# A change to a kernel

A Trainium2 kernel in raw Bass. Each change is traced through the code before it is run; then its result is given, and at the end why.

## The inputs

From the reference program:

~~~python
kernel_name = 'mk_seq_preln_d1_jaxref_r8_eccf03'
_drawn_inputs = setup_inputs
def setup_inputs(seed: int=0):
    np.random.seed(seed)
    _w = jnp.asarray
    def _L0_attn_setup():
        import jax, jax.numpy as jnp
        import numpy as np
        BATCH, SEQ, HIDDEN = (2, 512, 512)
        HEADS, HEAD_DIM, BLOCK = (32, 128, 32)
        LAYER_IDX, N_LAYERS = (1, 32)
        EPS = 1e-05
        def _decays():
            base = 1.0 / 2.0 ** (8.0 / HEADS)
            exponent = jnp.arange(HEADS, dtype=jnp.float32) + 1.0
            factor = 1.0 - LAYER_IDX / (N_LAYERS - 1 + 1e-05) + 1e-05
            slope = (base ** exponent * factor)[:, None, None]
            r = jnp.arange(BLOCK, dtype=jnp.float32) + 1.0
            q_decay = jnp.exp(-slope * r[:, None])
            k_decay = jnp.exp(-slope * (BLOCK - r)[:, None])
            diff = r[:, None] - r[None, :]
            diag = slope[None] * diff[None, None]
            diag = jnp.where(diag >= 0, -diag, -jnp.inf)
            diag_decay = jnp.exp(diag)
            block_decay = jnp.exp(-slope * BLOCK)
            return (q_decay, k_decay, diag_decay, block_decay)
        key = jax.random.key(seed)
        ks = jax.random.split(key, 5)
        s = 0.02
        return {'hidden_states': jax.random.normal(ks[0], (BATCH, SEQ, HIDDEN), jnp.float32), 'qkv_w': jax.random.normal(ks[1], (3 * HEADS * HEAD_DIM, HIDDEN), jnp.float32) * s, 'out_w': jax.random.normal(ks[2], (HIDDEN, HEADS * HEAD_DIM), jnp.float32) * s, 'gate_w': jax.random.normal(ks[3], (HEADS * HEAD_DIM, HIDDEN), jnp.float32) * s, 'norm_w': jnp.ones((HEADS * HEAD_DIM,), jnp.float32)}
    _L0_attn_in = _L0_attn_setup()
    def _L0_ffn_setup():
        import jax, jax.numpy as jnp
        import numpy as np
        TOP_K = 2
        key = jax.random.key(seed)
        k0, k1, k2 = jax.random.split(key, 3)
        B, S, D, H, E = (4, 256, 512, 512, 8)
        sc = 1.0 / np.sqrt(D).astype(np.float32)
        x = jax.random.normal(k0, (B, S, D), dtype=jnp.float32)
        W_gate = jax.random.normal(k1, (D, E), dtype=jnp.float32) * sc
        b_gate = jnp.zeros((E,), dtype=jnp.float32)
        W_e = jax.random.normal(k2, (E, D, H), dtype=jnp.float32) * sc
        b_e = jnp.zeros((E, H), dtype=jnp.float32)
        return {'x': x, 'W_gate': W_gate, 'b_gate': b_gate, 'W_e': W_e, 'b_e': b_e}
    _L0_ffn_in = _L0_ffn_setup()
    _d = {'L0_attn_hidden_states': _L0_attn_in['hidden_states'], 'L0_attn_qkv_w': _L0_attn_in['qkv_w'], 'L0_attn_out_w': _L0_attn_in['out_w'], 'L0_attn_gate_w': _L0_attn_in['gate_w'], 'L0_attn_norm_w': _L0_attn_in['norm_w'], 'L0_ffn_W_gate': _L0_ffn_in['W_gate'], 'L0_ffn_b_gate': _L0_ffn_in['b_gate'], 'L0_ffn_W_e': _L0_ffn_in['W_e'], 'L0_ffn_b_e': _L0_ffn_in['b_e']}
    _x0 = _d['L0_attn_hidden_states']
    _d['L0_attn_hidden_states'] = jax.random.normal(jax.random.fold_in(jax.random.key(seed), 1), (1, 1024, 512), dtype=_x0.dtype)
    del _x0
    return _d
def setup_inputs(seed=0):
    import zlib
    import numpy as np
    out = dict(_drawn_inputs(seed))
    spreads = {'L0_attn_norm_w': (1.0, 0.2), 'L0_ffn_b_gate': (0.0, 0.1), 'L0_ffn_b_e': (0.0, 0.1)}
    factors = {}
    for name, (base, spread) in spreads.items():
        noise = np.random.default_rng([zlib.crc32(name.encode()), seed]).standard_normal(out[name].shape)
        drawn = base * np.exp(spread * noise) if base else spread * noise
        out[name] = jnp.asarray(drawn.astype(out[name].dtype))
    for name, factor in factors.items():
        out[name] = (out[name] * factor).astype(out[name].dtype)
    return out
~~~

## The kernel

This version passes the check below. Parts that the changes do not touch are left out, as marked.

~~~python
from contextlib import ExitStack
import numpy as np
import concourse.bass as bass
from concourse import mybir
from concourse.alu_op_type import AluOpType as ALU
F32 = mybir.dt.float32
F32R = mybir.dt.float32r
BF16 = mybir.dt.bfloat16
I32 = mybir.dt.int32
ACT = mybir.ActivationFunctionType
AX_X = mybir.AxisListType.X
P = 128
TOKENS, HID = 1024, 512
HEADS, HD = 32, 128
EXPERTS, TOP_K = 8, 2
EPS = 1e-5
TILES = TOKENS // P
HC = HID // P
HALF = TOKENS // 2
WCOLS = 3 * HD + 2 * HD
V0 = 3 * HD
BANKS = 6
ORDER = [("q", 0), ("k", 0), ("q", 1), ("k", 1), ("g", 0), ("g", 1)]
BY_HALF = [("q", 0), ("k", 0), ("g", 0), ("q", 1), ("k", 1), ("g", 1)]
COL = {"q": 0, "k": HD, "g": 2 * HD}
PIECES = BANKS * HC // TILES
MASK, QD, KD, BD, NW = 0, HD, 2 * HD, 2 * HD + 1, 2 * HD + 2
CCOLS = 2 * HD + 3
KVN = TILES - 1
G2 = 2
LAST = HEADS + 1
FIRST = 4
ROW = HID + 4
IDC = HID
SLOT_TILES = (TOP_K * TOKENS + EXPERTS * (P - 1)) // P
AREA = TOKENS
DUMMY = EXPERTS * AREA // P
AHEAD = 7
DUMMIES = SLOT_TILES - TOP_K * TOKENS // P
TRI = 0
KTH = TRI + EXPERTS * EXPERTS
FULL = KTH + TOP_K
SLOT = FULL + EXPERTS
ENDS = SLOT + SLOT_TILES
BASE = ENDS + EXPERTS * EXPERTS
IDS = BASE + EXPERTS
SPARE = IDS + TILES
TURNS = 3
LEAD = SPARE + TURNS
LEADS = (SLOT_TILES + TURNS - 1) // TURNS * TURNS
UPPER = LEAD + LEADS
RCOLS = UPPER + P
LANE = TURNS * P
class Phase:
    def __init__(self, base, reg=None):
        self.base, self.reg, self.half = base, reg, base % 2
    def times(self, n, plus=0):
# ... lines 58 to 70 left out
def layer(nc, x, weights, experts, head_consts, w_gate, b_gate, b_exp, route_consts, out):
    with ExitStack() as ctx:
        def sb(name, shape, dt=F32):
            return ctx.enter_context(nc.sbuf_tensor(name, shape, dt))
        def here():
            return (nc.sbuf_base + 31) // 32 * 32
        def over(name, shape, place, dt=F32):
            return nc.alloc_sbuf_tensor_at(name, shape, dt, offset=place)
        def psum(name):
            return ctx.enter_context(nc.psum_tensor(name, [P, 512], F32))
        def sem(name):
            return ctx.enter_context(nc.semaphore(name))
        early = here()
        xh = sb("xh", [P, HC, TOKENS], F32R)
        xl = sb("xl", [P, HC, TOKENS], F32R)
        wh1, wl1 = (sb(n, [P, HC, WCOLS], F32R) for n in ("wh1", "wl1"))
        qT0, kT0, gT0, qdT0 = (sb(n, [P, TOKENS]) for n in ("qT0", "kT0", "gT0", "qdT0"))
        raw0 = sb("raw0", [P, HC, WCOLS])
        raw1 = sb("raw1", [P, HC, WCOLS])
        at_last = here() - 8 * HD
        qT1, kT1, gT1, qdT1 = (sb(n, [P, TOKENS]) for n in ("qT1", "kT1", "gT1", "qdT1"))
        v = sb("v", [P, TILES, 2 * HD])
        wh0, wl0 = (sb(n, [P, HC, WCOLS], F32R) for n in ("wh0", "wl0"))
        gh = [sb(f"gh{j}", [P, TOKENS], F32R) for j in range(2)]
        gl0 = sb("gl0", [P, TOKENS], F32R)
        at_gl = here()
        gl1 = sb("gl1", [P, TOKENS], F32R)
        gl = [gl0, gl1]
        raw, wh, wl = [raw0, raw1], [wh0, wh1], [wl0, wl1]
        qT, kT, gT, qdT = [qT0, qT1], [kT0, kT1], [gT0, gT1], [qdT0, qdT1]
        xs = sb("xs", [P, TILES, HID])
        at_rows = here()
        yacc = sb("yacc", [P, TILES, ROW])
        cst = [sb(f"cst{j}", [P, CCOLS]) for j in range(2)]
        kn_sb = sb("kn", [P, HD])
        pm_sb = sb("pm", [P, P])
        kv = [sb(f"kv{j}", [P, HD]) for j in range(2)]
        at_sq = here()
        sq = [sb(f"sq{j}", [P, HALF]) for j in range(2)]
        at_gt = here()
        gt = [sb(f"gt{j}", [P, HALF]) for j in range(2)]
        at_sqacc = here()
        sqacc = sb("sqacc", [P, TOKENS])
        ident = sb("ident", [P, P])
        ones = sb("ones", [P, 2])
        stats = sb("stats", [P, TILES, 6])
        mv = sb("mv", [P, TILES, 2])
        var = sb("var", [P, TILES])
        root = sb("root", [P, TILES])
        inv = sb("inv", [P, TILES])
        tmp = sb("tmp", [P, TILES])
        rstd = sb("rstd", [P, TILES])
        rs = sb("rs", [P, TILES])
        negm = sb("negm", [P, TILES])
        blank = sb("blank", [P, ROW])
        at_piece = here()
        piece = sb("piece", [P, HID])
        at_piece_hi = here()
        piece_hi = sb("piece_hi", [P, HID], F32R)
        piece_lo = over("piece_lo", [P, HID], at_piece, F32R)
        wg = sb("wg", [P, HC, EXPERTS])
        bg = sb("bg", [P, EXPERTS])
        rc = sb("rc", [P, RCOLS])
        upper = sb("upper", [P, P], BF16)
        every = sb("every", [P, P], BF16)
        base = sb("base", [P, EXPERTS], BF16)
        sel = sb("sel", [P, TILES, EXPERTS], BF16)
        lg = sb("lg", [P, 2, EXPERTS])
        more = over("more", [P, 2, EXPERTS, EXPERTS], at_piece)
        rank = sb("rank", [P, 2, EXPERTS])
        pick = sb("pick", [P, 2, TOP_K, EXPERTS])
        slots = sb("slots", [P, TILES, TOP_K], I32)
        full = sb("full", [P, EXPERTS, EXPERTS])
        count = sb("count", [P, EXPERTS])
        ends = sb("ends", [P, EXPERTS])
        past = over("past", [P, SLOT_TILES, EXPERTS], at_gt)
        which = sb("which", [P, SLOT_TILES])
        start = sb("start", [P, SLOT_TILES])
        slot_expert = sb("slot_expert", [P, SLOT_TILES], I32)
# ... lines 150 to 155 stand in the diff
        be = over("be", [P, EXPERTS, HID], early)
        we = over("we", [P, EXPERTS, 2, HC * HID], early + 4 * EXPERTS * HID, F32R)
        kv_last = [over(f"kv_last{j}", [P, HD], at_last + 4 * HD * j) for j in range(2)]
        xT = [over("xT0", [P, HC, P], at_sq), over("xT1", [P, HC, P], at_gt)]
        gxh = [over("gxh0", [P, HC, P], at_gl, F32R), over("gxh1", [P, HC, P], at_piece_hi, F32R)]
        gxl = [over("gxl0", [P, HC, P], at_gl + 4 * HC * P, F32R), over("gxl1", [P, HC, P], at_piece, F32R)]
        given = [over(f"given{k}", [P, TILES, HID], early + 4 * EXPERTS * HID + 4 * k * TILES * HID) for k in range(TOP_K)]
        rows = [over(f"rows{j}", [P, ROW], at_rows + 4 * (HID + 8) * j) for j in range(AHEAD)]
        z = gt
        relu = sq + [over(f"relu{j}", [P, HID], at_sqacc + 4 * HID * j) for j in range(2)]
        ps_proj = [psum(f"ps_proj{j}") for j in range(2)]
        ps_vo = psum("ps_vo")
        ps_t = psum("ps_t")
        ps_s = psum("ps_s")
        ps_kv = psum("ps_kv")
        ps_o = [psum(f"ps_o{j}") for j in range(2)]
        ps_out = [ps_vo, ps_proj[0], ps_proj[1], ps_kv]
        ps_x = [ps_o[0], ps_o[1], ps_kv, ps_s]
        ps_lg = [ps_proj[1], ps_proj[1], ps_proj[1], ps_vo]
        slots_at = nc.dram_tensor("slots_at", (DUMMY + DUMMIES, P, ROW), F32).ap()
        pieces_at = [nc.dram_tensor(n, (HEADS, P, HID), F32).ap() for n in ("pieces_hi", "pieces_lo")]
        slot_rows = slots_at.rearrange("n p c -> (n p) c")
        lanes = nc.dram_tensor("lanes", (LANE + TOP_K * TOKENS, HID), F32).ap()
        x_in = [sem(f"x_in{t}") for t in range(TILES)]
        raw_in = [sem(f"raw_in{j}") for j in range(2)]
        cst_in = [sem(f"cst_in{j}") for j in range(2)]
# ... lines 182 to 225 left out
        x2_ready = sem("x2_ready")
# ... lines 227 to 230 left out
        xT_ready = sem("xT_ready")
        logit_done = sem("logit_done")
        sel_ready = sem("sel_ready")
        place_done = sem("place_done")
        slot_ready = sem("slot_ready")
        scattered = sem("scattered")
        total_done = sem("total_done")
        plan_ready = sem("plan_ready")
        rows_in = [sem(f"rows_in{j}") for j in range(AHEAD)]
        gt_turned = sem("gt_turned")
        gxh_ready = sem("gxh_ready")
        gxl_ready = sem("gxl_ready")
        f_done = sem("f_done")
        z_ready = sem("z_ready")
        relu_ready = sem("relu_ready")
# ... lines 246 to 251 stand in the diff
        sum_ready = sem("sum_ready")
        step = sem("step")
        block = ctx.enter_context(nc.Block())
        G1 = TILES // 2
        GROUPS = TILES // G2
        GA, GB = HEADS - 2, HEADS - 1
        OLD = (HEADS // 2 - 2) * TILES
        PAIRED = OLD + TILES
        SEQ = [(h, s) for k in range(2) for h in (GA, GB) for s in range(k * G1, (k + 1) * G1)]
        SEQ_KV = [(h, s) for h, s in SEQ if s < KVN]
        PRE = 2
        LATE = 6
        ps_y = [ps_proj[0], ps_proj[1], ps_proj[0], ps_proj[1], ps_vo, ps_proj[0], ps_t, ps_kv]
        def chunk(h, s):
            return TILES * GA + SEQ.index((h, s))
# ... lines 267 to 275 left out
        def _(sp):
# ... lines 277 to 282 left out
            sp.dma_start(bg[:, :], b_gate.broadcast_to([P, EXPERTS])).then_inc(small_in, 16)
# ... lines 284 to 286 left out
            for k in range(DUMMIES):
                sp.dma_start(slots_at[DUMMY + k], blank[:, :]).then_inc(blanked, 16)
            def phase(g):
                attend, project, goes_out, before = g.flags()
                j = g.half
                if project:
# ... lines 293 to 300 left out
                    for k in range(2):
                        sp.dma_start(slots_at[g.times(2, k)], blank[:, :]).then_inc(blanked, 16)
# ... lines 303 to 314 left out
                return we[:, e, k, :].bitcast(F32).rearrange("p (c h) -> p c h", c=HC), pieces_at[k][HC * e:HC * (e + 1)].rearrange("c p h -> p c h")
            def expert(e):
                for k in range(2):
                    sp.dma_start(*weight(k, e)).then_inc(we_in[e], 16)
            sp.wait_ge(proj_done, BANKS * HEADS)
            sp.wait_ge(piece_sent, 32 * HEADS)
            sp.dma_start(be[:, :, :].rearrange("p e h -> p (e h)"),
                         b_exp.broadcast_to([P, EXPERTS * HID])).then_inc(be_in, 16)
            expert(0)
            sp.wait_ge(y_done, PAIRED)
            expert(1)
            sp.wait_ge(o_done, half(GA, 1) + 1)
            sp.wait_ge(gt_ready, half(GA, 1) + 1)
            expert(2)
            expert(3)
            sp.wait_ge(o_done, 2 * HEADS)
# ... lines 331 to 345 stand in the diff
            for n in range(AHEAD, SLOT_TILES):
                if n == AHEAD + 5:
                    for e in range(LATE, EXPERTS):
                        sp.wait_ge(we_in[e], 32)
                        sp.sem_inc(at_hand, 1)
                at = nc.sync.value_load(slot_tile[0:1, n:n + 1], min_val=0, max_val=DUMMY + DUMMIES - 1)
                sp.wait_ge(gt_turned, n - AHEAD + 1)
                sp.wait_ge(goes_ready, n - AHEAD + 1)
                sp.dma_start(rows[n % AHEAD][:, :], slots_at[at]).then_inc(rows_in[n % AHEAD], 16)
            sp.wait_ge(order_ready, 2)
            firsts = [nc.sync.value_load(first_lane[0:1, j:j + 1], min_val=16 * 2, max_val=16 * landed(SLOT_TILES - 1))
                      for j in range(TURNS)]
            for j in range(TURNS):
                sp.wait_ge(f_added[j], firsts[j])
            for k in range(2):
# ... lines 361 to 363 left out
            for n in range(SLOT_TILES - TURNS, SLOT_TILES):
# ... lines 365 to 372 left out
        def _(pool):
            nc.gpsimd.memset(ident[:, :], 0.0).then_inc(ident_made, 1)
            pool.wait_ge(ident_made, 1)
            nc.gpsimd.affine_select(out=ident[:, :], in_=ident[:, :], compare_op=ALU.not_equal, fill=1.0,
# ... lines 377 to 379 left out
            nc.gpsimd.memset(blank[:, :], 0.0).then_inc(blank_made, 1)
            for c in range(HC):
                pool.wait_ge(w_hi[0], c + 1)
                nc.gpsimd.tensor_tensor(wl[0][:, c, :], raw[0][:, c, :], wh[0][:, c, :].bitcast(F32),
                                        ALU.subtract).then_inc(w_lo[0], 1)
# ... lines 385 to 393 left out
            def add_squares(g, head, k):
# ... lines 395 to 397 left out
                nc.gpsimd.tensor_tensor(sqacc[:, cols], sqacc[:, cols], sq[k][:, :], ALU.add).then_inc(sq_added, 1)
            def phase(g):
# ... lines 400 to 403 left out
                if project:
                    pool.wait_ge(cst_in[j], g.pair(16, 16))
                    for k in range(2):
                        pool.wait_ge(proj_ready, g.times(BANKS, 2 * k + 1))
                        cols = slice(k * HALF, (k + 1) * HALF)
                        nc.gpsimd.tensor_tensor(
                            qdT[j][:, cols].rearrange("p (c i) -> p c i", i=P),
                            qT[j][:, cols].rearrange("p (c i) -> p c i", i=P),
                            cst[j][:, QD:QD + P].unsqueeze(1).broadcast_to([P, HALF // P, P]),
                            ALU.mult).then_inc(qd_ready, 1)
                if attend:
                    add_squares(g, -1, 0)
                if project:
                    pool.wait_ge(piece_hi_ready, g.times(1, 1))
                    nc.gpsimd.tensor_tensor(piece_lo[:, :], piece[:, :], piece_hi[:, :].bitcast(F32),
                                            ALU.subtract).then_inc(piece_lo_ready, 1)
# ... lines 420 to 425 left out
            def last_squares(h, k):
# ... lines 427 to 429 left out
                nc.gpsimd.tensor_tensor(sqacc[:, cols], sqacc[:, cols], sq[k][:, :], ALU.add).then_inc(sq_added, 1)
            def last_decayed(k):
                pool.wait_ge(proj_ready, bank("q", k))
                cols = slice(k * HALF, (k + 1) * HALF)
                nc.gpsimd.tensor_tensor(
                    qdT[1][:, cols].rearrange("p (c i) -> p c i", i=P),
                    qT[1][:, cols].rearrange("p (c i) -> p c i", i=P),
                    cst[1][:, QD:QD + P].unsqueeze(1).broadcast_to([P, HALF // P, P]),
                    ALU.mult).then_inc(qd_ready, 1)
            last_squares(GA - 1, 1)
            pool.wait_ge(cst_in[1], 16 * HEADS // 2)
            last_decayed(0)
            pool.wait_ge(piece_hi_ready, HEADS)
            nc.gpsimd.tensor_tensor(piece_lo[:, :], piece[:, :], piece_hi[:, :].bitcast(F32),
                                    ALU.subtract).then_inc(piece_lo_ready, 1)
            last_squares(GA, 0)
            last_decayed(1)
            last_squares(GB, 0)
            last_squares(GA, 1)
            last_squares(GB, 1)
            pool.wait_ge(ids_made, 1)
            pool.wait_ge(blanked, 16 * (DUMMY + DUMMIES))
            for t in range(TILES):
                pool.wait_ge(xn_ready, TILES + t + 1)
                pool.wait_ge(slot_ready, 2 * (t // G2 + 1))
                for k in range(TOP_K):
                    nc.gpsimd.indirect_dma_start(
                        slot_rows, bass.IndirectOffsetOnAxis(ap=slots[:, t, k:k + 1], axis=0),
                        yacc[:, t, :], None).then_inc(scattered, 16)
            def give_rows(n):
                if n >= TURNS:
                    pool.wait_ge(f_added[n % TURNS], 16 * landed(n - TURNS))
                pool.wait_ge(goes_ready, n + 1)
                pool.wait_ge(relu_ready, n + 1)
                nc.gpsimd.indirect_dma_start(
                    lanes, bass.IndirectOffsetOnAxis(ap=goes_to[:, n:n + 1], axis=0),
                    relu[n % 4][:, :], None).then_inc(f_added[n % TURNS], 16)
            for n in range(SLOT_TILES):
                give_rows(n)
        @block.scalar
        def _(act):
            def roots(cols, count):
                act.wait_ge(var_ready, count)
                nc.scalar.activation(root[:, cols], var[:, cols], ACT.Sqrt).then_inc(root_ready, 1)
            def x_hi(n):
                t = n % TILES
                act.wait_ge(xt_done, n + 1)
# ... lines 477 to 481 left out
            def phase(g):
# ... lines 483 to 494 left out
                for s in range(TILES):
                    if attend:
                        if s == 0:
                            act.wait_ge(cst_in[prev], g.pair(16, 16 * j))
                        if s < KVN:
                            act.wait_ge(t_done, g.times(KVN, s + 1 - KVN))
                            nc.scalar.activation(kn_sb[:, :], ps_t[:, 0:HD], ACT.Copy,
# ... lines 502 to 520 left out
                    if project:
                        for b, (what, th) in enumerate(ORDER):
# ... lines 523 to 536 left out
                    if s % 2 == 0:
                        if s == 0:
# ... lines 539 to 541 left out
                            elif before:
# ... lines 543 to 565 left out
            def keys(h, s):
# ... lines 567 to 569 left out
                nc.scalar.activation(kn_sb[:, :], ps_t[:, 0:HD], ACT.Copy,
# ... lines 571 to 592 left out
            def x2_norm(m):
                act.wait_ge(norm_ready, m + 1)
                for t in range(m * G2, (m + 1) * G2):
                    nc.scalar.activation(yacc[:, t, 0:HID], xs[:, t, :], ACT.Identity, bias=negm[:, t:t + 1],
# ... lines 597 to 664 left out
            def weigh(n):
# ... lines 666 to 668 left out
                nc.scalar.activation(relu[n % 4][:, :], z[n % 2][:, :], ACT.Relu,
                                     scale=1.0 / TOP_K).then_inc(relu_ready, 1)
            gathered_hi(0)
            for n in range(SLOT_TILES):
                if n + 1 < SLOT_TILES:
# ... lines 674 to 676 left out
            weigh(SLOT_TILES - 1)
        @block.vector
        def _(dve):
            links = [0]
            def link(ins):
                links[0] += 1
                ins.then_inc(step, 1)
                dve.wait_ge(step, links[0])
            def inverse_root(cols, count, dst, times=1.0):
                dve.wait_ge(root_ready, count)
                link(nc.vector.reciprocal(inv[:, cols], root[:, cols]))
                link(nc.vector.tensor_tensor(tmp[:, cols], inv[:, cols], inv[:, cols], ALU.mult))
                link(nc.vector.scalar_tensor_tensor(tmp[:, cols], tmp[:, cols], -0.5 * times, var[:, cols],
                                                    ALU.mult, ALU.mult))
                return nc.vector.scalar_tensor_tensor(dst[:, cols], tmp[:, cols], 1.5 * times, inv[:, cols],
                                                      ALU.add, ALU.mult)
            def norm_stats(t):
                link(nc.vector.bn_stats(stats[:, t, :], xs[:, t, :]))
                link(nc.vector.bn_aggr(mv[:, t, :], stats[:, t, :]))
            def variances(cols):
                nc.vector.tensor_scalar(var[:, cols], mv[:, cols, 1], EPS, None, ALU.add).then_inc(var_ready, 1)
            def normalise(cols, count):
                link(inverse_root(cols, count, rstd))
                for t in range(cols.start, cols.stop):
                    nc.vector.tensor_scalar(yacc[:, t, 0:HID], xs[:, t, :], mv[:, t, 0:1], rstd[:, t:t + 1],
                                            ALU.subtract, ALU.mult).then_inc(xn_ready, 1)
            def x_lo(n):
# ... lines 704 to 706 left out
                nc.vector.tensor_tensor(xl[:, :, cols], ps_x[n % G1][:, :].rearrange("p (c i) -> p c i", i=P),
                                        xh[:, :, cols].bitcast(F32), ALU.subtract).then_inc(xl_ready, 1)
            def w_lo_chunk(j, c, count, cols=WCOLS):
                dve.wait_ge(w_hi[j], count)
                nc.vector.tensor_tensor(wl[j][:, c, 0:cols], raw[j][:, c, 0:cols],
                                        wh[j][:, c, 0:cols].bitcast(F32), ALU.subtract).then_inc(w_lo[j], 1)
            def phase(g):
# ... lines 714 to 716 left out
                def gated(head, k):
# ... lines 718 to 720 left out
                    nc.vector.scalar_tensor_tensor(gt[k][:, :], gT[m][:, k * HALF:(k + 1) * HALF], 1.0,
                                                   ps_o[k][:, :], ALU.add, ALU.mult).then_inc(gt_ready, 1)
                def gated_lo(head, k):
# ... lines 724 to 726 left out
                    nc.vector.scalar_tensor_tensor(gl[m][:, cols], gt[k][:, :], cst[m][:, NW:NW + 1],
                                                   gh[m][:, cols].bitcast(F32),
                                                   ALU.mult, ALU.subtract).then_inc(gl_ready, 1)
                def add_y(t):
# ... lines 731 to 733 left out
                    nc.vector.tensor_tensor(yacc[:, t, 0:HID], yacc[:, t, 0:HID], ps_vo[:, :], ALU.add).then_inc(y_added, 1)
                for s in range(TILES):
                    if attend:
# ... lines 737 to 739 left out
                        nc.vector.tensor_tensor(pm_sb[:, :], ps_s[:, 0:P], cst[prev][:, MASK:MASK + P],
                                                ALU.mult).then_inc(pm_ready, 1)
# ... lines 742 to 751 left out
                    if attend and s < KVN:
# ... lines 753 to 755 left out
                        else:
                            dve.wait_ge(kv_ready, g.times(KVN, s - KVN))
                            nc.vector.scalar_tensor_tensor(kv[(s + 1) % 2][:, :], kv[s % 2][:, :],
                                                           cst[prev][:, BD:BD + 1], ps_kv[:, 0:HD],
                                                           ALU.mult, ALU.add).then_inc(kv_ready, 1)
# ... lines 761 to 788 left out
            def weighted(h, s):
# ... lines 790 to 792 left out
                nc.vector.tensor_tensor(pm_sb[:, :], ps_s[:, 0:P], cst[h - GA][:, MASK:MASK + P],
                                        ALU.mult).then_inc(pm_ready, 1)
            def state(h, s):
# ... lines 796 to 799 left out
                else:
                    dve.wait_ge(kv_ready, chunk_kv(h, s - 1) + 1)
                    nc.vector.scalar_tensor_tensor(held[(s + 1) % 2][:, :], held[s % 2][:, :],
                                                   cst[h - GA][:, BD:BD + 1], ps_kv[:, 0:HD],
                                                   ALU.mult, ALU.add).then_inc(kv_ready, 1)
            def last_gated(h, k):
# ... lines 806 to 808 left out
                nc.vector.scalar_tensor_tensor(gt[k][:, :], gT[m][:, k * HALF:(k + 1) * HALF], 1.0,
                                               ps_o[k][:, :], ALU.add, ALU.mult).then_inc(gt_ready, 1)
            def last_gated_lo(h, k):
# ... lines 812 to 814 left out
                nc.vector.scalar_tensor_tensor(gl[m][:, cols], gt[k][:, :], cst[m][:, NW:NW + 1],
                                               gh[m][:, cols].bitcast(F32),
                                               ALU.mult, ALU.subtract).then_inc(gl_ready, 1)
            def add_old(t):
                dve.wait_ge(y_done, OLD + t + 1)
                nc.vector.tensor_tensor(yacc[:, t, 0:HID], yacc[:, t, 0:HID], ps_vo[:, :], ALU.add).then_inc(y_added, 1)
            def rms(k):
                cols = slice(k * G1, (k + 1) * G1)
                dve.wait_ge(rms_done, k + 1)
                nc.vector.tensor_scalar(var[:, cols], ps_o[k][:, 0:2 * G1:2], 1.0 / (HEADS * HD), EPS,
                                        ALU.mult, ALU.add).then_inc(var_ready, 1)
                inverse_root(cols, PRE + 1 + 3 * k, rs, 0.5).then_inc(rs_ready, 1)
            def add_new(t):
                dve.wait_ge(y_last, t + 1)
                nc.vector.tensor_tensor(yacc[:, t, 0:HID], yacc[:, t, 0:HID], ps_y[t][:, :], ALU.add).then_inc(y_taken, 1)
            def x2(t):
                dve.wait_ge(rs_ready, t // G1 + 1)
                if t < G1:
                    dve.wait_ge(y_taken, t + 1)
                    total = yacc[:, t, 0:HID]
# ... lines 835 to 837 left out
                nc.vector.scalar_tensor_tensor(xs[:, t, :], total, rs[:, t:t + 1], xs[:, t, :],
                                               ALU.mult, ALU.add).then_inc(x2_ready, 1)
                dve.wait_ge(x2_ready, t + 1)
# ... lines 841 to 843 left out
            def group_norm(m):
                cols = slice(m * G2, (m + 1) * G2)
                link(inverse_root(cols, PRE + 2 + m + (m >= 2), rstd))
                nc.vector.scalar_tensor_tensor(negm[:, cols], mv[:, cols, 0], -1.0, rstd[:, cols],
                                               ALU.mult, ALU.mult).then_inc(norm_ready, 1)
            def choose(m):
# ... lines 850 to 853 left out
                link(nc.vector.tensor_tensor(lg[:, :, :], ps_lg[m][:, 0:G2 * EXPERTS].rearrange("p (t e) -> p t e", t=G2),
                                             bg[:, :].unsqueeze(1).broadcast_to([P, G2, EXPERTS]), ALU.add))
                other = lg[:, :, :].unsqueeze(2).broadcast_to(grid)
                own = lg[:, :, :].unsqueeze(3).broadcast_to(grid)
                lower = rc[:, TRI:TRI + EXPERTS * EXPERTS].rearrange("p (a b) -> p a b", a=EXPERTS)
                link(nc.vector.tensor_tensor(more[:, :, :, :], other, own, ALU.subtract))
                link(nc.vector.tensor_tensor(more[:, :, :, :], more[:, :, :, :],
                                             lower.unsqueeze(1).broadcast_to(grid), ALU.is_ge))
                link(nc.vector.tensor_reduce(rank[:, :, :], more[:, :, :, :], AX_X, ALU.add))
                nc.vector.tensor_scalar(sel[:, m * G2:(m + 1) * G2, :], rank[:, :, :], TOP_K - 0.5, None,
                                        ALU.is_lt).then_inc(sel_ready, 1)
                pairs = [P, G2, TOP_K, EXPERTS]
                kth = rc[:, KTH:KTH + TOP_K].unsqueeze(1).unsqueeze(3).broadcast_to(pairs)
                link(nc.vector.tensor_tensor(pick[:, :, :, :], rank[:, :, :].unsqueeze(2).broadcast_to(pairs), kth,
                                             ALU.is_equal))
            def place(m):
                pairs = [P, G2, TOP_K, EXPERTS]
                dve.wait_ge(place_done, G2 * (m + 1))
                spot = ps_s[:, 0:G2 * EXPERTS].rearrange("p (t e) -> p t e", t=G2).unsqueeze(2).broadcast_to(pairs)
                link(nc.vector.tensor_tensor(pick[:, :, :, :], pick[:, :, :, :], spot, ALU.mult))
                with nc.allow_low_precision(reason="sums of one whole number below 2 ** 13 and zeros"):
                    nc.vector.tensor_reduce(slots[:, m * G2:(m + 1) * G2, :], pick[:, :, :, :], AX_X,
                                            ALU.add).then_inc(slot_ready, 1)
                dve.wait_ge(slot_ready, 2 * m + 1)
                dve.wait_ge(ids_made, 1)
                nc.vector.tensor_tensor(yacc[:, m * G2:(m + 1) * G2, IDC + 1], slots[:, m * G2:(m + 1) * G2, 0],
                                        slots[:, m * G2:(m + 1) * G2, 1], ALU.max).then_inc(slot_ready, 1)
            def plan():
                grid = [P, EXPERTS, EXPERTS]
                dve.wait_ge(total_done, 1)
                link(nc.vector.tensor_tensor(full[:, :, :], ps_proj[0][:, 0:EXPERTS].unsqueeze(2).broadcast_to(grid),
                                             rc[:, FULL:FULL + EXPERTS].unsqueeze(1).broadcast_to(grid), ALU.is_gt))
                link(nc.vector.tensor_reduce(count[:, :], full[:, :, :], AX_X, ALU.add))
# ... lines 887 to 907 stand in the diff
                                            ALU.add).then_inc(order_ready, 1)
            def gathered_lo(n):
                dve.wait_ge(gxh_ready, n + 1)
                if n >= 2:
                    dve.wait_ge(f_done, n - 1)
                nc.vector.tensor_tensor(gxl[n % 2][:, :, :], ps_o[n % 2][:, :].rearrange("p (c i) -> p c i", i=P),
                                        gxh[n % 2][:, :, :].bitcast(F32), ALU.subtract).then_inc(gxl_ready, 1)
                if n == 0:
                    dve.wait_ge(order_ready, 2)
                link(nc.vector.tensor_scalar(lower[:, n:n + 1], rows[n % AHEAD][:, IDC + 1:IDC + 2], edge[:, n:n + 1],
                                             float(TOKENS), ALU.is_ge, ALU.mult))
                nc.vector.scalar_tensor_tensor(goes_to[:, n:n + 1], rows[n % AHEAD][:, IDC:IDC + 1],
                                               rc[:, SPARE + n % TURNS:SPARE + n % TURNS + 1],
                                               lower[:, n:n + 1], ALU.max, ALU.add).then_inc(goes_ready, 1)
            def add_bias(n):
                e = nc.vector.value_load(slot_expert[0:1, n:n + 1], min_val=0, max_val=EXPERTS - 1)
# ... lines 924 to 926 left out
                nc.vector.tensor_tensor(z[n % 2][:, :], ps_out[n % 4][:, :], be[:, e, :], ALU.add).then_inc(z_ready, 1)
# ... lines 928 to 949 left out
            nc.vector.tensor_tensor(wl[0][:, :, V0:], raw[0][:, :, V0:], wh[0][:, :, V0:].bitcast(F32),
                                    ALU.subtract).then_inc(w_lo[0], 1)
# ... lines 952 to 991 left out
            choose(0)
            rms(1)
            x2(4)
            place(0)
            x2(5)
            group_var(2)
            x2(6)
            group_norm(2)
            choose(1)
            x2(7)
            group_var(3)
            place(1)
            group_norm(3)
            choose(2)
            place(2)
# ... lines 1007 to 1013 stand in the diff
                if n >= 1:
                    add_bias(n - 1)
                if n + 1 < SLOT_TILES:
                    gathered_lo(n + 1)
            add_bias(SLOT_TILES - 1)
            dve.wait_ge(first_in, 2 * 16)
            for t in range(TILES):
                nc.vector.tensor_tensor(xs[:, t, :], xs[:, t, :], given[0][:, t, :], ALU.add).then_inc(first_added, 1)
            for t in range(TILES):
                dve.wait_ge(first_added, t + 1)
                dve.wait_ge(second_in[t], 16)
                nc.vector.tensor_tensor(xs[:, t, :], xs[:, t, :], given[1][:, t, :], ALU.add).then_inc(sum_ready, 1)
        @block.tensor
        def _(pe):
            def three(ps, stat, mov, first, last):
# ... lines 1029 to 1031 left out
            def transpose_x(n):
# ... lines 1033 to 1036 left out
                for c in range(HC):
                    last = nc.tensor.transpose(ps_x[n % G1][:, c * P:(c + 1) * P],
                                               yacc[:, t, c * P:(c + 1) * P], ident[:, :])
                last.then_inc(xt_done, 1)
            def phase(g):
# ... lines 1042 to 1044 left out
                def scores(s):
                    cols = slice(s * P, (s + 1) * P)
                    if s < KVN:
                        need(pe, kn_ready, g.times(KVN, s - KVN))
                        nc.tensor.transpose(ps_t[:, 0:HD], kT[prev][:, cols], ident[:, :]).then_inc(t_done, 1)
# ... lines 1050 to 1133 left out
            def scores(h, s):
# ... lines 1135 to 1138 left out
                if s < KVN:
                    pe.wait_ge(kn_ready, chunk_kv(h, s))
                    nc.tensor.transpose(ps_t[:, 0:HD], kT[j][:, cols], ident[:, :]).then_inc(t_done, 1)
# ... lines 1142 to 1196 left out
            def base_tile(t):
# ... lines 1198 to 1205 left out
                nc.tensor.matmul(ps_y[t][:, :], ident[:, :], yacc[:, t, 0:HID], start=True, stop=False)
# ... lines 1207 to 1226 left out
            def turn_x2(t):
# ... lines 1228 to 1230 left out
                elif t == G1 + 1:
# ... lines 1232 to 1234 left out
                for c in range(HC):
                    last = nc.tensor.transpose(ps_o[t % 2 if t >= G1 else 0][:, c * P:(c + 1) * P],
                                               yacc[:, t, c * P:(c + 1) * P], ident[:, :])
                last.then_inc(xt_done, 1)
            def logits(t):
# ... lines 1240 to 1246 left out
                if t == 6:
                    pe.wait_ge(x2_ready, 5)
# ... lines 1249 to 1253 left out
            def place(t):
                m = t // G2
                if t == 0:
                    pe.wait_ge(bits_ready, 3)
                    pe.wait_ge(pm_ready, TILES * HEADS)
                if m >= 1:
                    pe.wait_ge(slot_ready, 2 * m)
                pe.wait_ge(sel_ready, m + 1)
                spot = ps_s[:, t % G2 * EXPERTS:(t % G2 + 1) * EXPERTS]
                nc.tensor.matmul(spot, every[:, :], base[:, :], start=True, stop=False)
                for u in range(t):
                    nc.tensor.matmul(spot, every[:, :], sel[:, u, :], start=False, stop=False)
                nc.tensor.matmul(spot, upper[:, :], sel[:, t, :], start=False, stop=True).then_inc(place_done, 1)
            def totals():
                pe.wait_ge(sel_ready, GROUPS)
                pe.wait_ge(x2_ready, 6)
                for u in range(TILES):
                    last = nc.tensor.matmul(ps_proj[0][:, 0:EXPERTS], every[:, :], sel[:, u, :],
                                            start=u == 0, stop=u == TILES - 1)
                last.then_inc(total_done, 1)
            def keep_warm(n):
                pe.wait_ge(x2_ready, 7)
                for _ in range(n):
                    nc.tensor.matmul(ps_t[:, :], ident[:, :], blank[:, 0:HID], start=True, stop=True)
            def turn_rows(n):
                pe.wait_ge(rows_in[n % AHEAD], 16 * (n // AHEAD + 1))
                if n >= 2:
                    pe.wait_ge(gxl_ready, n - 1)
                else:
                    pe.wait_ge(xT_ready, TILES)
                for c in range(HC):
                    last = nc.tensor.transpose(ps_o[n % 2][:, c * P:(c + 1) * P],
                                               rows[n % AHEAD][:, c * P:(c + 1) * P], ident[:, :])
                last.then_inc(gt_turned, 1)
            def expert_tile(n):
                e = nc.tensor.value_load(slot_expert[0:1, n:n + 1], min_val=0, max_val=EXPERTS - 1)
                if n == 0:
                    pe.wait_ge(x2_ready, TILES)
                    pe.wait_ge(sel_ready, GROUPS)
                pe.wait_ge(at_hand, e + 1)
                if n >= 4:
                    pe.wait_ge(z_ready, n - 3)
                pe.wait_ge(gxl_ready, n + 1)
                for c in range(HC):
                    cols = slice(c * HID, (c + 1) * HID)
# ... lines 1299 to 1342 left out
            logits(1)
            base_tile(6)
            rms(1)
            new_tile(4)
            place(0)
            place(1)
            turn_x2(2)
            new_tile(5)
            turn_x2(3)
            base_tile(7)
            new_tile(6)
            logits(2)
            logits(3)
            new_tile(7)
            turn_x2(4)
            turn_x2(5)
            place(2)
            place(3)
            keep_warm(1)
            logits(4)
            logits(5)
            turn_x2(6)
            turn_x2(7)
            keep_warm(1)
            place(4)
            place(5)
            logits(6)
            logits(7)
            keep_warm(1)
# ... lines 1372 to 1379 stand in the diff
                    turn_rows(n + 1)
                expert_tile(n)
def head_constants():
    layer_idx, n_layers = 1, 32
    base = 1.0 / 2.0 ** (8.0 / HEADS)
    factor = 1.0 - layer_idx / (n_layers - 1 + 1e-05) + 1e-05
    slope = (base ** (np.arange(HEADS) + 1.0) * factor)[:, None, None]
    r = np.arange(P) + 1.0
    diff = r[None, :] - r[:, None]
    mask = np.where(diff >= 0, np.exp(-slope * np.maximum(diff, 0)), 0.0)
    qd = np.broadcast_to(np.exp(-slope * r), (HEADS, P, P))
    kd = np.exp(-slope * (P - r)[:, None])
    bd = np.broadcast_to(np.exp(-slope * P), (HEADS, P, 1))
    return np.concatenate([mask, qd, kd, bd], axis=2).astype(np.float32)
def landed(n):
    return n // TURNS + 1
def route_constants():
# ... lines 1397 to 1399 left out
    c[:, KTH:FULL] = np.arange(TOP_K)
    c[:, FULL:SLOT] = P * np.arange(EXPERTS)
    c[:, SLOT:ENDS] = np.arange(SLOT_TILES)
    c[:, ENDS:BASE] = np.tril(np.ones((EXPERTS, EXPERTS))).reshape(-1)
    c[0, BASE:IDS] = AREA * np.arange(EXPERTS)
# ... lines 1405 to 1407 left out
    c[:, LEAD:UPPER] = np.where(np.arange(LEADS) < SLOT_TILES, np.arange(LEADS), 2 * SLOT_TILES)
    c[:, UPPER:] = np.triu(np.ones((P, P)), 1)
    return c
def kernel(**inputs):
    import concourse.bacc as bacc
    from concourse.bass_utils import run_bass_kernel_spmd
    a = {k.split("_", 1)[1]: np.asarray(val) for k, val in inputs.items()}
    x = np.ascontiguousarray(a["attn_hidden_states"]).reshape(TOKENS, HID)
    def transposed(w):
        return w.T.reshape(HC, P, -1).transpose(1, 0, 2)
    qkv = a["attn_qkv_w"].reshape(HEADS, 3, HD, HID)
    gate = a["attn_gate_w"].reshape(HEADS, HD, HID)
# ... lines 1420 to 1434 left out
    experts = a["ffn_W_e"].reshape(EXPERTS * HC, P, HID)
# ... lines 1436 to 1438 left out
    arrays = {
        "x": x, "weights": weights, "experts": experts, "head_consts": consts,
        "w_gate": w_gate, "b_gate": a["ffn_b_gate"].reshape(1, EXPERTS),
        "b_exp": a["ffn_b_e"].reshape(1, EXPERTS * HID),
# ... lines 1443 to 1447 left out
    out = nc.dram_tensor("out", (TOKENS, HID), F32, kind="ExternalOutput").ap()
    layer(nc, *aps, out)
    r = run_bass_kernel_spmd(nc, [arrays], core_ids=[0])
    return r.results[0]["out"].reshape(1, TOKENS, HID)
~~~

## The check

Each version is built for the chip and then run in the instruction-level simulator with its race detector on. The run must end, and the outputs must be finite and agree with the reference within bounds. A version can fail by a data race, a semaphore race, a deadlock, NaN or inf, wrong values, a read of memory that it has not written, or a refusal by the build. The simulator fills memory that was never written with NaN and refuses most reads of bytes that still belong to an earlier tile.

## Change 1, to the kernel above

~~~diff
--- before.py
+++ after.py
@@ -150,6 +150,10 @@
         slot_tile = sb("slot_tile", [P, SLOT_TILES], I32)
         leads = sb("leads", [P, LEADS])
         first_lane = sb("first_lane", [P, TURNS], I32)
+        shifted = sb("shifted", [P, EXPERTS])
+        unused = sb("unused", [P, SLOT_TILES])
+        place_of = sb("place_of", [P, SLOT_TILES])
+        sent_first = sb("sent_first", [P, AHEAD], I32)
         edge = sb("edge", [P, SLOT_TILES])
         lower = sb("lower", [P, SLOT_TILES])
         goes_to = sb("goes_to", [P, SLOT_TILES], I32)
@@ -246,6 +250,7 @@
         f_added = [sem(f"f_added{j}") for j in range(3)]
         order_ready = sem("order_ready")
         goes_ready = sem("goes_ready")
+        unused_ready = sem("unused_ready")
         first_in = sem("first_in")
         first_added = sem("first_added")
         second_in = [sem(f"second_in{t}") for t in range(TILES)]
@@ -331,15 +336,17 @@
             sp.wait_ge(gt_ready, 2 * HEADS)
             for e in range(4, LATE):
                 expert(e)
-            sp.wait_ge(plan_ready, 2)
+            sp.wait_ge(plan_ready, 3)
             places = [nc.sync.value_load(slot_tile[0:1, n:n + 1], min_val=0, max_val=DUMMY + DUMMIES - 1)
                       for n in range(AHEAD)]
             for e in range(LATE):
                 sp.wait_ge(we_in[e], 32)
                 sp.sem_inc(at_hand, 1)
+            for n in range(AHEAD):
+                sent = nc.sync.value_load(sent_first[0:1, n:n + 1], min_val=16, max_val=16 * TILES * TOP_K)
+                sp.wait_ge(scattered, sent)
+                sp.dma_start(rows[n][:, :], slots_at[places[n]]).then_inc(rows_in[n], 16)
             sp.wait_ge(scattered, 16 * TILES * TOP_K)
-            for n in range(AHEAD):
-                sp.dma_start(rows[n][:, :], slots_at[places[n]]).then_inc(rows_in[n], 16)
             sp.wait_ge(y_last, TILES)
             for e in range(LATE, EXPERTS):
                 expert(e)
@@ -887,21 +894,32 @@
                 upto = rc[:, ENDS:ENDS + EXPERTS * EXPERTS].rearrange("p (a b) -> p a b", a=EXPERTS)
                 link(nc.vector.tensor_tensor(full[:, :, :], upto, count[:, :].unsqueeze(1).broadcast_to(grid), ALU.mult))
                 link(nc.vector.tensor_reduce(ends[:, :], full[:, :, :], AX_X, ALU.add))
+                link(nc.vector.tensor_scalar(shifted[:, :], ends[:, :], ends[:, EXPERTS - 1:], float(SLOT_TILES),
+                                             ALU.subtract, ALU.add))
                 wide = [P, SLOT_TILES, EXPERTS]
                 numbers = rc[:, SLOT:SLOT + SLOT_TILES]
-                link(nc.vector.tensor_tensor(past[:, :, :], ends[:, :].unsqueeze(1).broadcast_to(wide),
+                nc.vector.tensor_scalar(unused[:, :], numbers, ends[:, EXPERTS - 1:], float(SLOT_TILES),
+                                        ALU.add, ALU.is_lt).then_inc(unused_ready, 1)
+                link(nc.vector.tensor_tensor(past[:, :, :], shifted[:, :].unsqueeze(1).broadcast_to(wide),
                                              numbers.unsqueeze(2).broadcast_to(wide), ALU.is_le))
                 link(nc.vector.tensor_reduce(which[:, :], past[:, :, :], AX_X, ALU.add))
-                nc.vector.tensor_scalar(slot_expert[:, :], which[:, :], float(EXPERTS - 1), None,
-                                        ALU.min).then_inc(plan_ready, 1)
+                nc.vector.tensor_copy(slot_expert[:, :], which[:, :]).then_inc(plan_ready, 1)
                 link(nc.vector.tensor_tensor(past[:, :, :], past[:, :, :], count[:, :].unsqueeze(1).broadcast_to(wide), ALU.mult))
                 link(nc.vector.tensor_reduce(start[:, :], past[:, :, :], AX_X, ALU.add))
-                link(nc.vector.scalar_tensor_tensor(which[:, :], which[:, :], float(AREA // P), numbers, ALU.mult, ALU.add))
+                dve.wait_ge(unused_ready, 1)
+                nc.vector.tensor_scalar(sent_first[:, :], unused[:, 0:AHEAD], 16.0 - 16.0 * TILES * TOP_K,
+                                        16.0 * TILES * TOP_K, ALU.mult, ALU.add).then_inc(plan_ready, 1)
+                link(nc.vector.tensor_scalar(place_of[:, :], numbers, ends[:, EXPERTS - 1:], -float(SLOT_TILES),
+                                             ALU.add, ALU.add))
+                link(nc.vector.scalar_tensor_tensor(place_of[:, :], unused[:, :], float(DUMMY + DUMMIES), place_of[:, :],
+                                                    ALU.mult, ALU.add))
+                link(nc.vector.scalar_tensor_tensor(which[:, :], which[:, :], float(AREA // P), place_of[:, :],
+                                                    ALU.mult, ALU.add))
                 nc.vector.tensor_tensor(slot_tile[:, :], which[:, :], start[:, :], ALU.subtract).then_inc(plan_ready, 1)
                 nc.vector.tensor_scalar(edge[:, :], slot_expert[:, :], float(AREA), float(AREA),
                                         ALU.mult, ALU.add).then_inc(order_ready, 1)
                 link(nc.vector.tensor_tensor(leads[:, :], rc[:, LEAD:LEAD + LEADS],
-                                             ends[:, EXPERTS - 2:EXPERTS - 1].broadcast_to([P, LEADS]), ALU.is_lt))
+                                             shifted[:, EXPERTS - 2:EXPERTS - 1].broadcast_to([P, LEADS]), ALU.is_lt))
                 link(nc.vector.tensor_scalar(leads[:, :], leads[:, :], 16.0, None, ALU.mult))
                 with nc.allow_low_precision(reason="sums of whole numbers below 2 ** 8"):
                     nc.vector.tensor_reduce(first_lane[:, :], leads[:, :].rearrange("p (a j) -> p j a", j=TURNS), AX_X,
@@ -1007,7 +1025,7 @@
             choose(3)
             place(3)
             plan()
-            dve.wait_ge(plan_ready, 2)
+            dve.wait_ge(plan_ready, 3)
             dve.wait_ge(be_in, 16)
             gathered_lo(0)
             for n in range(SLOT_TILES):
@@ -1372,8 +1390,8 @@
             place(6)
             place(7)
             totals()
-            keep_warm(9)
-            pe.wait_ge(plan_ready, 2)
+            keep_warm(5)
+            pe.wait_ge(plan_ready, 3)
             turn_rows(0)
             for n in range(SLOT_TILES):
                 if n + 1 < SLOT_TILES:
~~~

### Trace

1. The diff, hunk by hunk.
 - Allocation: `shifted`, `unused`, `place_of` (F32) and `sent_first` (I32, 7 columns) are new SBUF tensors, about 256 bytes per partition together.
 - Semaphore: `unused_ready` is new.
 - SP queue: `plan_ready` goes from 2 to 3. The first seven row loads move ahead of the full `scattered` wait, each behind its own `sp.wait_ge(scattered, sent)`.
 - Vector `plan()`: slot numbering is shifted so that the unused slots come first. `slot_expert`, `slot_tile`, `sent_first` and `leads` are computed anew.
 - Vector main line: `plan_ready` 3.
 - Tensor queue: `keep_warm(9)` becomes `keep_warm(5)`, and `plan_ready` becomes 3.

2. Space. 256 bytes is small, and the total is not formed here. `here()` rounds to 32, so the aligned overlays stay aligned. Nothing more is settled here.

3. Constants. SLOT_TILES = (2048 + 8·127)//128 = 23. DUMMY = 8·1024//128 = 64. DUMMIES = 23 − 16 = 7. AHEAD = 7. With total T = `ends[7]`, T lies in 16..23. `shifted[e]` = ends[e] − T + 23, so `shifted[7]` = 23.

4. Slot mapping. Take T = 20. `unused` is n + 20 < 23, so n = 0, 1, 2.
 - For n = 0, `past` tests shifted[e] <= 0. The least shifted[0] is 3, so which = 0 and start = 0. `place_of` = 0 + 20 − 23 = −3, plus 71 gives 68. For n = 2 it gives 70, the last dummy.
 - For n = 3, `place_of` = 0, and slot_tile = 8·which + 0 − start, the first real tile.
 - For n = 22, shifted[7] = 23 > 22, so which is at most 7 and dropping the `min` is harmless.
 - The least T, 16, gives dummies 64..70, within the `value_load` bounds. The mapping holds.

5. Chain ordering in `plan()`. `unused` is written with `unused_ready`, and `dve.wait_ge(unused_ready, 1)` stands before both readers. `shifted` and `place_of` go through `link`. The new scalar operands are [P, 1] F32 pointers with F32 immediates, and the Trainium skill's VectorE page allows a [P, 1] operand. `slot_expert` is read by `edge` after several linked later instructions, as before. `plan_ready` has three increments: `slot_expert`, `sent_first`, `slot_tile`. All waits ask for 3, so none of the three can be missed.

6. `leads`. LEAD padding is 46, above any shifted[6] (at most 23), so padding never counts. The counted slots n < shifted[6] include the unused ones, which also go through `give_rows` and increment `f_added`. Blank rows carry 0 in IDC and IDC + 1. `edge` for expert 0 is 1024, so `lower` = 0 and the row goes to the spare lane of its turn. The arithmetic is consistent.

7. Are the dummy tiles written before the early load? Pool runs `pool.wait_ge(blanked, 16 * (DUMMY + DUMMIES))` before any scatter, so any increment of `scattered` comes after all blanks have landed. The source of the early load is initialised.

8. What does the early wait promise? `sent_first` = unused·(16 − 256) + 256: 16 for an unused slot, 256 otherwise. For T = 20 the SP queue waits 16, 16, 16, then 256. Sixteen scatters share `scattered`, and Pool issues them with no wait on one another's completion. A count of 16 therefore proves at most one scatter's worth of engine completions, and the DMA page of the Trainium skill warns that two DMAs in flight on one semaphore can fill the count together. Does anything depend on more than that?

9. The destination. `sp.dma_start(rows[n][:, :], ...)` writes `rows[n]`. It is defined by `rows = [over(f"rows{j}", [P, ROW], at_rows + 4 * (HID + 8) * j) ...]`. The place is set by `at_rows = here()`, and the very next line is `yacc = sb("yacc", [P, TILES, ROW])`. So `rows` lies on `yacc`.
 - ROW = 516 floats. `rows[0]` covers floats 0..515, exactly `yacc[:, 0, :]`.
 - `rows[1]` covers 520..1035: most of `yacc[:, 1, :]` (516..1031) and the first four floats of tile 2.
 - `rows[2]` covers 1040..1555: tile 2 (1032..1547) and the start of tile 3.

10. Who still reads those bytes? The scatters use `yacc[:, t, :]` as their source, two per tile (k = 0, 1). Before the change, `sp.wait_ge(scattered, 16 * TILES * TOP_K)` stood ahead of all seven loads, so all sixteen reads were over. Now `rows[0]` may be overwritten when `scattered` is 16. Even counted as strictly sequential, that closes only t = 0, k = 0; the scatter t = 0, k = 1 still reads floats 0..515. For `rows[1]`, the scatters of tiles 1 and 2 (increments 3 to 6, count 96) are uncovered.

11. Could another wait cover them? `plan_ready` comes from VectorE after `place(3)` and `totals()`. That follows the computing of `slots`, and neither `plan()` nor the printed vector or tensor lines wait on `scattered`. `we_in`, `y_done`, `o_done` and `gt_ready` do not depend on it. The reads by `turn_x2` are covered, since `sel_ready` for every group lies behind `plan_ready`; the DMA reads by Pool are not. The moved `sp.wait_ge(scattered, 16 * TILES * TOP_K)` now comes after the loads.

12. Does the case arise? It needs T < 23. The routed counts sum to 2048 over eight experts, each rounded up to 128, so T is typically about 20 and n = 0 is unused. Only T = 23 avoids it, which is most unlikely.

13. Remaining places. The later loads for n >= AHEAD follow `gt_turned` and the full scatter wait. `keep_warm(5)` writes only `ps_t` and shortens an idle filler. No cycle of waits appears: the scatters do not depend on the early rows.

14. Weighing. The mapping, the bounds and the counts hold. The fault is that blank rows are loaded over `yacc` while unordered scatters still read it, which holds on every schedule with an unused slot. The wait for 16 on a semaphore shared by sixteen DMAs in flight is itself suspect, and might be reported first as a semaphore race. Wrong values could follow if a scatter read blanks, but the race detector should stop earlier. The forecast is a data race between the SP load into `rows[n]` and the Pool scatter reading `yacc`.

Verdict before the run: it fails with a data race (chance of passing: 9 in 100).

### Result

The version failed with a semaphore race.

~~~text
SemaphoreRace: SP (I-7738) waits for semaphore $175 scattered >= 16, which can be met by Pool (I-970) (incremented it to 16) and also by Pool (I-1029) (incremented it to 256): on hardware the wait may pass after either.
~~~

## Trying a fix

Steps 8 and 14 found it: SP's wait for `scattered` >= 16 can be met by Pool I-970, to 16, or Pool I-1029, to 256. Steps 9 and 10 add the bytes at stake. The repair tried here gives per-tile completion and ordered increments.

~~~diff
--- before.py
+++ after.py
@@ -239,4 +239,5 @@
         slot_ready = sem("slot_ready")
         scattered = sem("scattered")
+        tile_sent = [sem(f"tile_sent{t}") for t in range(TILES)]
         total_done = sem("total_done")
         plan_ready = sem("plan_ready")
@@ -344,5 +345,6 @@
                 sp.sem_inc(at_hand, 1)
             for n in range(AHEAD):
-                sent = nc.sync.value_load(sent_first[0:1, n:n + 1], min_val=16, max_val=16 * TILES * TOP_K)
+                sp.wait_ge(scattered, 16 * TOP_K * (n + 2))
+                sent = nc.sync.value_load(sent_first[0:1, n:n + 1], min_val=16 * TOP_K, max_val=16 * TILES * TOP_K)
                 sp.wait_ge(scattered, sent)
                 sp.dma_start(rows[n][:, :], slots_at[places[n]]).then_inc(rows_in[n], 16)
@@ -463,5 +465,8 @@
                     nc.gpsimd.indirect_dma_start(
                         slot_rows, bass.IndirectOffsetOnAxis(ap=slots[:, t, k:k + 1], axis=0),
-                        yacc[:, t, :], None).then_inc(scattered, 16)
+                        yacc[:, t, :], None).then_inc(tile_sent[t], 16)
+            for t in range(TILES):
+                pool.wait_ge(tile_sent[t], 16 * TOP_K)
+                pool.sem_inc(scattered, 16 * TOP_K)
             def give_rows(n):
                 if n >= TURNS:
@@ -908,5 +913,5 @@
                 link(nc.vector.tensor_reduce(start[:, :], past[:, :, :], AX_X, ALU.add))
                 dve.wait_ge(unused_ready, 1)
-                nc.vector.tensor_scalar(sent_first[:, :], unused[:, 0:AHEAD], 16.0 - 16.0 * TILES * TOP_K,
+                nc.vector.tensor_scalar(sent_first[:, :], unused[:, 0:AHEAD], 16.0 * TOP_K - 16.0 * TILES * TOP_K,
                                         16.0 * TILES * TOP_K, ALU.mult, ALU.add).then_inc(plan_ready, 1)
                 link(nc.vector.tensor_scalar(place_of[:, :], numbers, ends[:, EXPERTS - 1:], -float(SLOT_TILES),
~~~

Pool now raises `scattered` in order, 32 per finished tile, up to the old 256. Each load `n` first waits for tiles 0 to n + 1, which hold every `yacc` byte under `rows[n]`; a used slot still waits for all. Pool waits only on scatters already issued, so no cycle arises. Risks are eight more semaphores, an increment of 32, a left-out use of `scattered`, and a detector that treats the scatters as touching the dummy tiles. A pass is likely. Chance of passing: 80 in 100.

The patched version passed the check.

The run confirms that Pool's ordered increments of 32 settle the race; the patched version was not run on a chip. The patch cures the fault and closes the overwrite of `yacc`, which no run reported. It gives up some overlap: an unused slot's load waits for tiles 0 to n + 1, although `rows[0]` lies on tile 0 alone, and `give_rows(0)` now follows every scatter's completion. The Pool hunk and the static wait were not tested apart.

## Why change 1 failed

The deciding rule, for a wait that counts the increments of DMAs in flight, is about the increments that it does not count: they are safe only when ordered after the wait or after the increments it counted. The Trainium skill's DMA page supports the doubt, since two DMAs in flight can fill one count together. Before the change, the full total left no increment uncounted.

A chip could give wrong results (not run). Sixteen counts do not show that any scatter has finished reading `yacc`, and the load into `rows[n]` overwrites it.

The trace in hindsight. Step 8 reached the cause: "A count of 16 therefore proves at most one scatter's worth of engine completions". Step 14 granted that it "might be reported first as a semaphore race" and still forecast a data race. It gave no reason for that order: its "the race detector should stop earlier" compares the data race with wrong values, not with the semaphore race. `sp.wait_ge(scattered, sent)` stands directly before the load on the same queue, so the ambiguous wait is met before the load that would conflict.

Step 14's "holds on every schedule with an unused slot" is too strong: a schedule in which the scatters finish early would overlap nothing, although nothing guarantees the order.

The numbers of steps 9 and 10 recount correctly, including the count of 96. The overwrite of `yacc` is a real second fault in the code, though no run reported it. In the kernel before the change the full `scattered` wait ahead of the seven loads prevented it. In the patched version `sp.wait_ge(scattered, 16 * TOP_K * (n + 2))` does, because the scatters of tiles 0 to n + 1 have then finished.

To carry over. When a change waits for part of a semaphore's total, check whether several DMAs in flight increment it without order among them; if so, the count identifies what has finished only when every increment that it leaves out is ordered after the wait or after the increments that it counted. The full total leaves none out. Weigh that wait before any data conflict of the instruction that follows it.
